# A change to a kernel

A Trainium2 kernel in raw Bass. Each change is traced through the code before it is run; then its result is given, and at the end why.

## The inputs

From the reference program:

~~~python
kernel_name = 'mk_gnn_ffn_d1_gnn_r8_9b30be'
~~~

The reference program's inputs, by name, type and shape:

~~~text
x: float32 [1250, 512]
src: int32 [21250]
dst: int32 [21250]
edge_attr_64: float32 [21250, 64]
L0_gnn_W1: float32 [1088, 512]
L0_gnn_b1: float32 [512]
L0_gnn_W2: float32 [512, 512]
L0_gnn_b2: float32 [512]
L0_gnn_W3: float32 [1024, 512]
L0_gnn_b3: float32 [512]
L0_gnn_W4: float32 [512, 512]
L0_gnn_b4: float32 [512]
L0_gnn_gamma: float32 [512]
L0_gnn_beta: float32 [512]
L0_ffn_Wq: float32 [512, 1024]
L0_ffn_bq: float32 [1024]
L0_ffn_keys: float32 [8, 2, 256, 64]
L0_ffn_w_down: float32 [65536, 512]
L0_ffn_w_up: float32 [65536, 512]
~~~

## The kernel

This version passes the check below. Parts that the changes do not touch are left out, as marked.

~~~python
import concourse.bass as bass
from concourse import mybir
# ... lines 3 to 9 stand in the diff
    AX = mybir.AxisListType.X
    NODES, D = x.shape
    EC, EDGES = ea_t.shape
    R = src_cols.shape[0]
    NT = NODES // R
    ET = EDGES // R
    KC = D // 128
    HEADS, TOPK = 8, 8
    HALF = keys_t.shape[0] // 2
    NKEYS = keys_t.shape[1] // HEADS
    PICKS = HEADS * TOPK
    CPT = ET // NT
    EPS = 1e-5
# ... lines 23 to 28 stand in the diff
    with ctx:
        def sb(name, shape, dt=f32):
            return ctx.enter_context(nc.sbuf_tensor(name, shape, dt))
        def sem(name):
            return ctx.enter_context(nc.semaphore(name))
        def sems(name, n):
            return [sem(f"{name}{k}") for k in range(n)]
        def static(i):
            return isinstance(i, int)
        def need(eng, s, value):
            if not isinstance(value, int) or value > 0:
                eng.wait_ge(s, value)
        def wait_alone(eng, s, value):
            need(eng, s, value)
            if not isinstance(value, int):
                eng.sem_inc(passed, 1)
        P_d = nc.dram_tensor("P_d", (NODES, D), f32, kind="Internal").ap()
# ... lines 46 to 53 stand in the diff
        srcc = sb("srcc", [R, ET], i32)
        dsti = sb("dsti", [R, ET], i32)
        dstf = sb("dstf", [R, ET])
        sidx = sb("sidx", [R, ET], i32)
        dummy = sb("dummy_row", [R, 1])
        ones = sb("ones", [R, 128])
# ... lines 60 to 62 left out
        eps = sb("eps", [128, 1])
        ln2 = sb("ln2", [128, 1])
        b1b, b2b, b3b, b4b = (sb(n, [128, D]) for n in ("b1b", "b2b", "b3b", "b4b"))
        gab, beb = sb("gab", [128, D]), sb("beb", [128, D])
        bqc = sb("bqc", [128, HEADS])
        iota8 = sb("iota8", [R, TOPK])
        w1a = sb("w1a", [128, 2 * KC, D])
# ... lines 70 to 76 stand in the diff
        w3a, w4 = w1a[:, 0:KC, :], w1a[:, KC:2 * KC, :]
        def carve(at, rows, *dims):
            n = 1
            for d in dims:
                n *= d
            v = wide[0:rows, at:at + n]
            if len(dims) == 2:
                v = v.rearrange("p (a b) -> p a b", a=dims[0])
            elif len(dims) == 3:
                v = v.rearrange("p (a b c) -> p a b c", a=dims[0], b=dims[1])
            return v, at + n
        c_in, c_w1, c_w3, c_cst, c_cst2 = sem("c_in"), sem("c_w1"), sem("c_w3"), sem("c_cst"), sem("c_cst2")
        passed = sem("passed")
        c_idx, c_wlate = sem("c_idx"), sem("c_wlate")
        n_x, n_row = sems("n_x", 2), sems("n_row", 2)
        n_stat, n_mv, n_lv, n_rs, n_xn = (sem(n) for n in ("n_stat", "n_mv", "n_lv", "n_rs", "n_xn"))
        n_T, n_xt, n_mm, n_ev, n_evp = (sem(n) for n in ("n_T", "n_xt", "n_mm", "n_ev", "n_evp"))
        n_dc, n_dup, n_dd, n_m, n_sx = (sem(n) for n in ("n_dc", "n_dup", "n_dd", "n_m", "n_sx"))
        n_cs, n_any, n_sh = sem("n_cs"), sem("n_any"), sem("n_sh")
        n_st, n_sto, n_zero = sems("n_st", 2), sems("n_sto", 2), sem("n_zero")
        at = 0
        xt, at = carve(at, R, 2, D)
        xn, at = carve(at, R, 2, D)
        xnT, at = carve(at, 128, 2, KC, 128)
        pqr, at = carve(at, R, 2, 3, D)
        zero, at = carve(at, R, D)
        rows0, at = carve(at, 128, 2, CPT * R)
        rows0 = rows0.bitcast(i32)
        st, at = carve(at, R, 2, 6)
        mv, at = carve(at, R, 2, 2)
        lv, at = carve(at, R, 2, 2)
        dc, at = carve(at, R, CPT)
# ... lines 109 to 115 stand in the diff
            @block.sync
            def _(sp):
                for dst_, src_ in ((srcc, src_cols), (dsti, dst_cols)):
                    sp.dma_start(dst_[:, :], src_).then_inc(c_idx, 16)
                sp.dma_start(w1a[:, :, :], W1[0:2 * D, :].rearrange("(k p) n -> p k n", p=128)).then_inc(c_w1, 16)
                sp.dma_start(w3x[:, :, :], W3[0:D, :].rearrange("(k p) n -> p k n", p=128)).then_inc(c_w1, 16)
                def step(c, i):
                    if c < NT or not static(i):
                        need(sp, n_xn, c + 2 * i - 1)
                        sp.dma_start(xt[:, c % 2, :], rows_of(x, c + 2 * i)).then_inc(n_x[c % 2], 16)
                        need(sp, n_dup, (c + 2 * i - 1) * CPT)
                        sp.dma_start(rows0[:, c % 2, :],
                                     dst_row[0:1, bass.ds((c + 2 * i) * (CPT * R), CPT * R)]
                                     .to_broadcast([128, CPT * R])).then_inc(n_row[c % 2], 16)
                    t = c - 2
                    if t >= 0:
                        sp.wait_ge(n_ev, 2 * (t + 2 * i) + 2)
                        sp.wait_ge(n_evp, t + 2 * i + 1)
                        for k, table in enumerate((P_d, Q_d, R_d)):
                            sp.dma_start(rows_of(table, t + 2 * i), pqr[:, t % 2, k, :]).then_inc(n_st[t % 2], 16)
# ... lines 136 to 142 left out
                for k in range(2):
                    sp.wait_ge(n_st[k], 48 * (NT // 2))
# ... lines 145 to 151 stand in the diff
                pool.memset(before[:, :], 1.0).then_inc(c_cst, 1)
                pool.wait_ge(c_cst, 2)
                pool.affine_select(out=ident[:, :], in_=ident[:, :], compare_op=ALU.not_equal, fill=1.0,
                                   base=0, pattern=[[-1, 128]], channel_multiplier=1).then_inc(c_cst, 1)
                pool.affine_select(out=before[:, :], in_=before[:, :], compare_op=ALU.is_gt, fill=0.0,
                                   base=0, pattern=[[-1, 128]], channel_multiplier=1).then_inc(c_cst, 1)
                pool.iota(dummy[:, :], [[0, 1]], base=NODES, channel_multiplier=1,
                          allow_small_or_imprecise_dtypes=True).then_inc(c_cst, 1)
                pool.iota(iota8[:, :], [[1, TOPK]], base=0, channel_multiplier=0,
                          allow_small_or_imprecise_dtypes=True).then_inc(c_cst, 1)
                pool.memset(eps[:, :], EPS).then_inc(c_cst, 1)
                pool.memset(ln2[:, :], LN2).then_inc(c_cst, 1)
                pool.memset(zero[:, :], 0.0).then_inc(c_cst, 1)
                pool.memset(ones[:, :], 1.0).then_inc(c_cst, 1)
            @block.scalar
            def _(act):
# ... lines 168 to 212 left out
            def _(dve):
# ... lines 214 to 266 left out
            def _(pe):
                pe.wait_ge(c_cst, 10)
                def step(c, i):
                    if c < NT or not static(i):
# ... lines 271 to 273 left out
                        for k in range(KC):
                            last = pe.transpose(banks[c % 2][:, 128 * k:128 * k + R],
# ... lines 276 to 278 left out
                    if t >= 0:
# ... lines 280 to 282 left out
                        for m in range(3):
                            for k in range(KC):
                                w = w1a[:, m * KC + k, :] if m < 2 else w3x[:, k, :]
                                last = pe.matmul(banks[2 + 3 * (t % 2) + m][0:R, :], xnT[:, t % 2, k, 0:R], w,
# ... lines 287 to 305 left out
        e_u, e_c, e_v, e_ln, e_r, e_h = (sem(n) for n in ("e_u", "e_c", "e_v", "e_ln", "e_r", "e_h"))
        e_hT, e_ms, e_ix, e_sc, e_sci = sem("e_hT"), sem("e_ms"), sem("e_ix"), sems("e_sc", 2), sem("e_sci")
        e_dcol = sem("e_dcol")
        at = 0
        G, at = carve(at, R, 4, 2, D)
        X, at = carve(at, R, 4, 2 * D)
        U, at = carve(at, R, 2, 2 * D)
        V, at = carve(at, R, 2, 2 * D)
        H, at = carve(at, R, 4, 2 * D)
        hT, at = carve(at, 128, 2, KC, 128)
        sel, at = carve(at, R, 2, R)
        ea, at = carve(at, EC, 2, 2 * R)
        rowb, at = carve(at, 128, 2, 2 * R)
        rowb = rowb.bitcast(i32)
        gix, at = carve(at, R, 4, 2)
        gix = gix.bitcast(i32)
        six, at = carve(at, R, 4, 1)
# ... lines 323 to 329 stand in the diff
        def span(c, i):
            if not static(i):
                return 0, 2 * D
            return (0 if c < ET else D), (2 * D if c >= LAG else D)
        def run(eng, step, first=0, last=ET + 9):
# ... lines 335 to 341 left out
        def edges(plain):
            HS = 4 if plain else 2
            with nc.Block() as block:
                @block.sync
                def _(sp):
                    def load(g, j):
                        if g < ET // 2:
                            need(sp, e_E, 2 * (g + 2 * j) - 2)
                            sp.dma_start(ea[:, g % 2, :], ea_t[:, bass.ds((g + 2 * j) * (2 * R), 2 * R)])\
                              .then_inc(e_ea[g % 2], 16)
                        q = -1 if plain else g - 3
                        if q >= 0:
                            need(sp, e_sel, 2 * (q + 2 * j) - 2)
                            sp.dma_start(rowb[:, q % 2, :],
                                         dst_row[0:1, bass.ds((q + 2 * j) * (2 * R), 2 * R)].to_broadcast([128, 2 * R]))\
                              .then_inc(e_row[q % 2], 16)
# ... lines 358 to 365 left out
                def _(pool):
# ... lines 367 to 398 left out
                def _(act):
# ... lines 400 to 482 left out
                def _(pe):
                    def step(c, i):
                        n = c + 4 * i
                        if in_range(c - 4, i):
# ... lines 487 to 489 left out
                            for k in range(KC):
                                last = pe.transpose(Tb[t % 2][:, 128 * k:128 * k + R],
# ... lines 492 to 506 left out
                        if in_range(c - 5, i):
# ... lines 508 to 510 left out
                            for k in range(KC):
                                last = pe.matmul(Wb[t % 2][0:R, :], hT[:, t % 2, k, 0:R], w2[:, k, :],
                                                 start=(k == 0), stop=(k == KC - 1))
                            last.then_inc(e_W2, 1)
                    run(pe, step)
        two_of_a_node = nc.values_load(shared[:, :], min_val=0, max_val=1)
        with nc.If(two_of_a_node == 0):
# ... lines 518 to 742 stand in the diff
            nonlocal at2
            v = spare2[:, at2:at2 + n]
            at2 += n
            return v if dt is f32 else v.bitcast(dt)
        top = small(2 * PICKS).rearrange("p (h a k) -> p h a k", h=HEADS, a=2)
# ... lines 748 to 760 left out
        inner = small(2 * TOPK).rearrange("p (s k) -> p s k", s=2)
        vals = small(2 * TOPK).rearrange("p (s k) -> p s k", s=2)
        spare3 = w3x[0:R, :, :].rearrange("p k n -> p (k n)")
        dg = spare3[:, 0:8 * 128].rearrange("p (s n) -> p s n", s=8)
        comb = spare3[:, 2 * D:3 * D]
# ... lines 766 to 865 stand in the diff
                H3 = [R, HEADS, TOPK, TOPK]
                comb4 = comb.rearrange("p (h i j) -> p h i j", h=HEADS, i=TOPK)
                eq4 = eq.rearrange("p (h i j) -> p h i j", h=HEADS, i=TOPK)
                def finish(tq, s):
                    n = [0]
                    def link(ins):
                        n[0] += 1
                        ins.then_inc(f_fin, 1)
                        wait_alone(dve, f_fin, tq * FIN + n[0])
                    dve.wait_ge(f_top, tq * HEADS + HEADS)
# ... lines 876 to 878 left out
                    for h in range(HEADS):
                        last = dve.max(out=best[:, h, :], in_=comb[:, 64 * h:64 * (h + 1)])
                    last.then_inc(f_m2, 1)
                    wait_alone(dve, f_m2, tq + 1)
                    link(dve.tensor_tensor(ex, best, best[:, :, 0:1].to_broadcast([R, HEADS, TOPK]), ALU.subtract))
                    for h in range(HEADS):
                        last = dve.max_index(pos[:, h, :], best[:, h, :], comb[:, 64 * h:64 * (h + 1)])
# ... lines 886 to 893 left out
                    dve.scalar_tensor_tensor(idx[:, s, :], hi_f.rearrange("p h k -> p (h k)"), float(NKEYS),
                                             lo_f.rearrange("p h k -> p (h k)"), ALU.mult, ALU.add).then_inc(f_idx, 1)
                    dve.wait_ge(f_e, tq + 1)
                    link(dve.tensor_reduce(es, ex, AX, ALU.add))
                    dve.reciprocal(er, es).then_inc(f_rc, 1)
                    dve.wait_ge(f_rc, tq + 1)
                    dve.tensor_tensor(prob[:, s], ex, er.unsqueeze(2).to_broadcast([R, HEADS, TOPK]), ALU.mult)\
# ... lines 901 to 911 stand in the diff
                            j = h * TOPK + k
# ... lines 913 to 993 stand in the diff
    from concourse import mybir as mb
    from concourse.bass_utils import run_bass_kernel_spmd
    a = {k: np.asarray(v) for k, v in inputs.items()}
    rows = 125
    src, dst, ea = a["src"], a["dst"], a["edge_attr_64"]
    keys = a["L0_ffn_keys"]
# ... lines 1000 to 1022 left out
~~~

## The check

Each version is built for the chip and then run in the instruction-level simulator with its race detector on. The run must end, and the outputs must be finite and agree with the reference within bounds. A version can fail by a data race, a semaphore race, a deadlock, NaN or inf, wrong values, a read of memory that it has not written, or a refusal by the build. The simulator fills memory that was never written with NaN and refuses most reads of bytes that still belong to an earlier tile. The race detector takes semaphore waits and drains, with what follows from them, as order. Queue order serves between TensorE's matmuls and transposes, except in the row-tile case below; on another engine it does not order a compute instruction's write after an earlier compute instruction's read, whatever the distance. It also counts as data races, when nothing orders them, two engines on one PSUM bank and 32-partition quadrant, reads included; two matmuls from different row tiles of one tiling mode into one bank and quadrant; and two Pool instructions in which different Q7 cores both read or both write the same 16 partitions, the cores being counted from each operand's start partition. A wait on an engine's compute instruction covers its earlier compute instructions. Most reads of SBUF or PSUM bytes last written under another tensor's name are refused, padding included.

## Change 1, to the kernel above

~~~diff
--- before.py
+++ after.py
@@ -3,7 +3,7 @@
 from contextlib import ExitStack
 def gnn_peer_kernel(nc, x, src_cols, dst_cols, dst_row, ea_t, W1, b1, W2, b2, W3, b3, W4, b4,
                     gamma, beta, Wq, bq_cols, keys_t, w_du, out):
-    f32, bf16 = mybir.dt.float32, mybir.dt.bfloat16
+    f32 = mybir.dt.float32
     i32, u32 = mybir.dt.int32, mybir.dt.uint32
     ALU = mybir.AluOpType
     ACT = mybir.ActivationFunctionType
@@ -23,6 +23,7 @@
     LN2 = 0.6931471805599453
     ACT_TABLES = "natural_log_exp_and_others"
     UMAX = 1e9
+    WIDE = 28960
     RING = 16
     assert NT * R == NODES and ET * R == EDGES and CPT * NT == ET and NT % 2 == 0
     ctx = ExitStack()
@@ -46,8 +47,6 @@
         Q_d = nc.dram_tensor("Q_d", (NODES, D), f32, kind="Internal").ap()
         R_d = nc.dram_tensor("R_d", (NODES, D), f32, kind="Internal").ap()
         xn_d = nc.dram_tensor("xn_d", (NODES, D), f32, kind="Internal").ap()
-        x2_d = nc.dram_tensor("x2_d", (NODES, D), f32, kind="Internal").ap()
-        xf_d = nc.dram_tensor("xf_d", (NODES, D), f32, kind="Internal").ap()
         agg_d = [nc.dram_tensor(f"agg{k}_d", (NODES + R, D), f32, kind="Internal").ap() for k in range(2)]
         ident = sb("ident", [128, 128])
         before = sb("before", [128, 128])
@@ -70,7 +69,7 @@
         w1c = sb("w1c", [EC, D])
         w2 = sb("w2", [128, KC, D])
         w3x = sb("w3x", [128, KC, D])
-        wide = sb("wide", [128, 20480])
+        wide = sb("wide", [128, WIDE])
         wq = sb("wq", [128, KC, HEADS * 128])
         keys = sb("keys", [128, HEADS * NKEYS])
         banks = [ctx.enter_context(nc.psum_tensor(f"bank{k}", [128, 512], f32)) for k in range(8)]
@@ -109,7 +108,7 @@
         dd, at = carve(at, R, CPT)
         mm, at = carve(at, R, CPT)
         hit, at = carve(at, R, 4, R)
-        assert at <= 20480
+        assert at <= WIDE
         def rows_of(table, t):
             return table[bass.ds(t * R, R), :]
         with nc.Block() as block:
@@ -145,7 +144,8 @@
                 sp.wait_ge(n_mm, NT)
                 sp.dma_start(w3a, W3[D:2 * D, :].rearrange("(k p) n -> p k n", p=128)).then_inc(c_wlate, 16)
                 sp.dma_start(w4, W4.rearrange("(k p) n -> p k n", p=128)).then_inc(c_wlate, 16)
-                sp.wait_ge(c_wlate, 32)
+                sp.dma_start(wq[:, :, :], Wq.rearrange("(k p) n -> p k n", p=128)).then_inc(c_wlate, 16)
+                sp.dma_start(keys[:, :], keys_t).then_inc(c_wlate, 16)
             @block.gpsimd
             def _(pool):
                 pool.memset(ident[:, :], 0.0).then_inc(c_cst, 1)
@@ -323,7 +323,7 @@
         six = six.bitcast(i32)
         dcol, at = carve(at, R, 2, 1)
         msum = H[:, 2:4].rearrange("p s (a n) -> p (s a) n", a=2)
-        assert at <= 20480
+        assert at <= WIDE
         Eb, Tb, Wb, Sb = banks[0:2], banks[2:4], banks[4:6], banks[6:8]
         def in_range(c, i, lo=0, hi=ET):
             return not static(i) or lo <= c < hi
@@ -518,225 +518,39 @@
             edges(True)
         with nc.Else():
             edges(False)
-        m_in, m_in2, m_wq = sems("m_in", 2), sems("m_in2", 2), sem("m_wq")
+        m_in, m_in2 = sem("m_in"), sem("m_in2")
         m_ag, m_T, m_aT, m_3, m_x = (sem(n) for n in ("m_ag", "m_T", "m_aT", "m_3", "m_x"))
         m_u, m_c, m_v, m_ln, m_r, m_h = (sem(n) for n in ("m_u", "m_c", "m_v", "m_ln", "m_r", "m_h"))
         m_T2, m_hT, m_4, m_y1, m_y = (sem(n) for n in ("m_T2", "m_hT", "m_4", "m_y1", "m_y"))
-        m_s, m_mv, m_lv, m_rs, m_ch, m_o = (sem(n) for n in ("m_s", "m_mv", "m_lv", "m_rs", "m_ch", "m_o"))
-        m_st = sems("m_st", 2)
-        at = 0
-        A, at = carve(at, R, 2, 3, D)
-        XN, at = carve(at, R, 2, 2, D)
-        AG, at = carve(at, R, 2, D)
-        aT, at = carve(at, 128, 2, KC, 128)
-        MX, at = carve(at, R, 4, D)
-        MU, at = carve(at, R, 2, D)
-        MV, at = carve(at, R, 2, D)
-        MH, at = carve(at, R, 2, D)
-        hT3, at = carve(at, 128, 2, KC, 128)
-        Y, at = carve(at, R, 2, D)
-        XO, at = carve(at, R, 2, 2, D)
-        sty, at = carve(at, R, 2, 6)
-        mvy, at = carve(at, R, 2, 2)
-        lvy, at = carve(at, R, 2, 2)
-        assert at <= 20480
-        def run3(eng, step, last=NT + 3):
-            for n in range(4):
-                step(n, 0)
-            with eng.Fori(0, (NT - 4) // 2) as i:
-                step(4, i)
-                step(5, i)
-            for n in range(NT, last):
-                step(n, 0)
-        with nc.Block() as block:
-            @block.sync
-            def _(sp):
-                sp.dma_start(wq[:, :, :], Wq.rearrange("(k p) n -> p k n", p=128)).then_inc(m_wq, 16)
-                sp.dma_start(keys[:, :], keys_t).then_inc(m_wq, 16)
-                def step(c, i):
-                    n = c + 2 * i
-                    if in_range(c, i, 0, NT):
-                        s = c % 2
-                        need(sp, m_ag, n - 1)
-                        need(sp, m_x, n - 1)
-                        for k, table in enumerate((agg_d[0], agg_d[1], R_d)):
-                            sp.dma_start(A[:, s, k, :], rows_of(table, n)).then_inc(m_in[s], 16)
-                    if in_range(c - 1, i, 0, NT):
-                        s = (c - 1) % 2
-                        need(sp, m_o, n - 2)
-                        sp.dma_start(XN[:, s, 0, :], rows_of(xn_d, n - 1)).then_inc(m_in2[s], 16)
-                        sp.dma_start(XN[:, s, 1, :], rows_of(x, n - 1)).then_inc(m_in2[s], 16)
-                run3(sp, step)
-                sp.wait_ge(m_wq, 32)
-            @block.gpsimd
-            def _(pool):
-                def step(c, i):
-                    if in_range(c - 3, i, 0, NT):
-                        t = c - 3
-                        pool.wait_ge(m_o, c + 2 * i - 2)
-                        for k, table in enumerate((x2_d, xf_d)):
-                            pool.dma_start(rows_of(table, t + 2 * i), XO[:, t % 2, k, :]).then_inc(m_st[t % 2], 16)
-                run3(pool, step)
-                for k in range(2):
-                    pool.wait_ge(m_st[k], 32 * (NT // 2))
-            @block.scalar
-            def _(act):
-                act.preload_act_table_set(ACT_TABLES)
-                def step(c, i):
-                    n = c + 2 * i
-                    if in_range(c - 3, i, 0, NT):
-                        s = (c - 3) % 2
-                        act.wait_ge(m_mv, 2 * n - 5)
-                        act.activation(lvy[:, s, 0:1], mvy[:, s, 1:2], ACT.Ln, bias=eps[0:R, :]).then_inc(m_lv, 1)
-                        act.wait_ge(m_lv, 2 * n - 5)
-                        act.activation(lvy[:, s, 1:2], lvy[:, s, 0:1], ACT.Exp, scale=-0.5).then_inc(m_rs, 1)
-                    if in_range(c - 1, i, 0, NT):
-                        s = (c - 1) % 2
-                        act.wait_ge(m_x, n)
-                        act.activation(MU[:, s, :], MX[:, s, :], ACT.Exp).then_inc(m_u, 1)
-                    if in_range(c, i, 0, NT):
-                        s = c % 2
-                        act.wait_ge(m_T, n + 1)
-                        need(act, m_3, n - 1)
-                        act.activation(aT[:, s, :, 0:R],
-                                       banks[s][:, :].rearrange("p (k r) -> p k r", k=KC)[:, :, 0:R],
-                                       ACT.Copy).then_inc(m_aT, 1)
-                    if in_range(c - 1, i, 0, NT):
-                        s = (c - 1) % 2
-                        act.wait_ge(m_v, n)
-                        act.activation(MV[:, s, :], MV[:, s, :], ACT.Ln, bias=1.0).then_inc(m_ln, 1)
-                        act.wait_ge(m_ln, n)
-                        act.activation(MV[:, s, :], MV[:, s, :], ACT.Exp, bias=ln2[0:R, :], scale=-1.0).then_inc(m_r, 1)
-                    if in_range(c - 2, i, 0, NT):
-                        s = (c - 2) % 2
-                        act.wait_ge(m_T2, n - 1)
-                        need(act, m_4, n - 3)
-                        act.activation(hT3[:, s, :, 0:R],
-                                       banks[4 + s][:, :].rearrange("p (k r) -> p k r", k=KC)[:, :, 0:R],
-                                       ACT.Copy).then_inc(m_hT, 1)
-                    if in_range(c - 3, i, 0, NT):
-                        s = (c - 3) % 2
-                        act.wait_ge(m_mv, 2 * n - 4)
-                        act.activation(lvy[:, s, 0:1], mvy[:, s, 1:2], ACT.Ln, bias=eps[0:R, :]).then_inc(m_lv, 1)
-                        act.wait_ge(m_lv, 2 * n - 4)
-                        act.activation(lvy[:, s, 1:2], lvy[:, s, 0:1], ACT.Exp, scale=-0.5).then_inc(m_rs, 1)
-                run3(act, step)
-            @block.vector
-            def _(dve):
-                def step(c, i):
-                    n = c + 2 * i
-                    if in_range(c, i, 0, NT):
-                        s = c % 2
-                        dve.wait_ge(m_in[s], 48 * (c // 2 + i + 1))
-                        need(dve, m_T, n - 1)
-                        dve.tensor_tensor(AG[:, s, :], A[:, s, 0, :], A[:, s, 1, :], ALU.add).then_inc(m_ag, 1)
-                    if in_range(c - 3, i, 0, NT):
-                        s = (c - 3) % 2
-                        dve.wait_ge(m_y, n - 2)
-                        dve.bn_stats(sty[:, s, :], Y[:, s, :]).then_inc(m_s, 1)
-                        wait_alone(dve, m_s, 2 * n - 5)
-                        dve.bn_aggr(mvy[:, s, :], sty[:, s, :]).then_inc(m_mv, 1)
-                    if in_range(c - 1, i, 0, NT):
-                        s = (c - 1) % 2
-                        dve.wait_ge(m_u, n)
-                        dve.tensor_scalar(MU[:, s, :], MU[:, s, :], UMAX, 1.0, ALU.min, ALU.add).then_inc(m_c, 1)
-                        dve.wait_ge(m_c, n)
-                        dve.tensor_tensor(MV[:, s, :], MU[:, s, :], MU[:, s, :], ALU.mult).then_inc(m_v, 1)
-                    if in_range(c - 3, i, 0, NT):
-                        s = (c - 3) % 2
-                        q = 4 * (n - 3)
-                        x2 = XO[:, s, 0, :]
-                        dve.wait_ge(m_rs, 2 * n - 5)
-                        need(dve, m_st[s], 32 * ((c - 3) // 2 + i))
-                        dve.tensor_scalar(x2, Y[:, s, :], mvy[:, s, 0:1], lvy[:, s, 1:2],
-                                          ALU.subtract, ALU.mult).then_inc(m_ch, 1)
-                        dve.wait_ge(m_ch, q + 1)
-                        dve.tensor_tensor(x2, x2, gab[0:R, :], ALU.mult).then_inc(m_ch, 1)
-                        dve.wait_ge(m_ch, q + 2)
-                        dve.tensor_tensor(x2, x2, beb[0:R, :], ALU.add).then_inc(m_ch, 1)
-                        dve.wait_ge(m_ch, q + 3)
-                        dve.tensor_tensor(x2, x2, XN[:, s, 1, :], ALU.add).then_inc(m_ch, 1)
-                        dve.wait_ge(m_ch, q + 4)
-                        dve.bn_stats(sty[:, s, :], x2).then_inc(m_s, 1)
-                        wait_alone(dve, m_s, 2 * n - 4)
-                        dve.bn_aggr(mvy[:, s, :], sty[:, s, :]).then_inc(m_mv, 1)
-                    if in_range(c - 1, i, 0, NT):
-                        s = (c - 1) % 2
-                        dve.wait_ge(m_r, n)
-                        need(dve, m_T2, n - 2)
-                        dve.scalar_tensor_tensor(MH[:, s, :], MV[:, s, :], 1.0, MX[:, s, :],
-                                                 ALU.subtract, ALU.mult, reverse0=True).then_inc(m_h, 1)
-                    if in_range(c, i, 0, NT):
-                        s = c % 2
-                        dve.wait_ge(m_3, n + 1)
-                        dve.tensor_tensor(MX[:, s, :], banks[2 + s][0:R, :], A[:, s, 2, :], ALU.add).then_inc(m_x, 1)
-                    if in_range(c - 3, i, 0, NT):
-                        s = (c - 3) % 2
-                        dve.wait_ge(m_rs, 2 * n - 4)
-                        dve.tensor_scalar(XO[:, s, 1, :], XO[:, s, 0, :], mvy[:, s, 0:1], lvy[:, s, 1:2],
-                                          ALU.subtract, ALU.mult).then_inc(m_o, 1)
-                    if in_range(c - 2, i, 0, NT):
-                        s = (c - 2) % 2
-                        dve.wait_ge(m_in2[s], 32 * ((c - 2) // 2 + i + 1))
-                        dve.wait_ge(m_4, n - 1)
-                        dve.tensor_tensor(Y[:, s, :], banks[6 + s][0:R, :], XN[:, s, 0, :], ALU.add).then_inc(m_y1, 1)
-                        dve.wait_ge(m_y1, n - 1)
-                        dve.tensor_tensor(Y[:, s, :], Y[:, s, :], b4b[0:R, :], ALU.add).then_inc(m_y, 1)
-                run3(dve, step)
-            @block.tensor
-            def _(pe):
-                def step(c, i):
-                    n = c + 2 * i
-                    if in_range(c - 2, i, 0, NT):
-                        s = (c - 2) % 2
-                        pe.wait_ge(m_h, n - 1)
-                        need(pe, m_hT, n - 3)
-                        for k in range(KC):
-                            last = pe.transpose(banks[4 + s][:, 128 * k:128 * k + R],
-                                                MH[:, s, 128 * k:128 * (k + 1)], ident[0:R, 0:R])
-                        last.then_inc(m_T2, 1)
-                    if in_range(c, i, 0, NT):
-                        s = c % 2
-                        pe.wait_ge(m_ag, n + 1)
-                        need(pe, m_aT, n - 1)
-                        for k in range(KC):
-                            last = pe.transpose(banks[s][:, 128 * k:128 * k + R],
-                                                AG[:, s, 128 * k:128 * (k + 1)], ident[0:R, 0:R])
-                        last.then_inc(m_T, 1)
-                    if in_range(c - 2, i, 0, NT):
-                        s = (c - 2) % 2
-                        pe.wait_ge(m_hT, n - 1)
-                        need(pe, m_y1, n - 3)
-                        for k in range(KC):
-                            last = pe.matmul(banks[6 + s][0:R, :], hT3[:, s, k, 0:R], w4[:, k, :],
-                                             start=(k == 0), stop=(k == KC - 1))
-                        last.then_inc(m_4, 1)
-                    if in_range(c, i, 0, NT):
-                        s = c % 2
-                        pe.wait_ge(m_aT, n + 1)
-                        need(pe, m_x, n - 1)
-                        for k in range(KC):
-                            last = pe.matmul(banks[2 + s][0:R, :], aT[:, s, k, 0:R], w3a[:, k, :],
-                                             start=(k == 0), stop=(k == KC - 1))
-                        last.then_inc(m_3, 1)
-                run3(pe, step)
-        f_xq, f_x, f_x2, f_w, f_out = sem("f_xq"), sems("f_x", 2), sems("f_x2", 2), sems("f_w", RING), sems("f_out", 2)
+        m_s, m_mv, m_lv, m_rs, m_ch, m_xf = (sem(n) for n in ("m_s", "m_mv", "m_lv", "m_rs", "m_ch", "m_xf"))
+        f_w, f_out = sems("f_w", RING), sems("f_out", 2)
         f_T, f_xT, f_q, f_qs, f_s = (sem(n) for n in ("f_T", "f_xT", "f_q", "f_qs", "f_s"))
         f_m, f_top, f_fin, f_e, f_idx = (sem(n) for n in ("f_m", "f_top", "f_fin", "f_e", "f_idx"))
         f_in, f_val, f_dg, f_pe, f_o = (sem(n) for n in ("f_in", "f_val", "f_dg", "f_pe", "f_o"))
-        f_m2, f_rc, f_prob = sem("f_m2"), sem("f_rc"), sem("f_prob")
-        NW = RING * 2 * D
-        ring = wide[0:R, 0:NW].rearrange("p (j n) -> p j n", j=RING)
-        at = NW
-        xq, at = carve(at, R, D)
+        f_m2, f_rc, f_prob, f_xc, f_xr = (sem(n) for n in ("f_m2", "f_rc", "f_prob", "f_xc", "f_xr"))
+        at = 0
+        ring, at = carve(at, R, RING, 2 * D)
+        A, at = carve(at, R, 3, D)
+        XN, at = carve(at, R, 2, D)
+        AG, at = carve(at, R, D)
+        aT, at = carve(at, 128, KC, 128)
+        MX, at = carve(at, R, D)
+        MU, at = carve(at, R, D)
+        MV, at = carve(at, R, D)
+        MH, at = carve(at, R, D)
+        hT3, at = carve(at, 128, KC, 128)
+        Y, at = carve(at, R, D)
+        x2n, at = carve(at, R, D)
+        xfn, at = carve(at, R, D)
         xqT, at = carve(at, 128, KC, 128)
         qh, at = carve(at, 128, 2, 128)
-        obuf, at = carve(at, R, 2, D)
-        assert at <= 20480
-        spare = w1a[0:R, :, :].rearrange("p k n -> p (k n)")
-        xc = spare[:, 0:2 * D].rearrange("p (s n) -> p s n", s=2)
-        xr = spare[:, 2 * D:4 * D].rearrange("p (s n) -> p s n", s=2)
-        junk = spare[:, 4 * D:8 * D].rearrange("p (s n) -> p s n", s=4)
+        xc, at = carve(at, R, 2, D)
+        xr, at = carve(at, R, 2, D)
+        sty, at = carve(at, R, 6)
+        mvy, at = carve(at, R, 2)
+        lvy, at = carve(at, R, 2)
+        junk, at = carve(at, R, 4, D)
+        assert at <= WIDE
         spare2 = w2[0:R, :, :].rearrange("p k n -> p (k n)")
         at2 = 0
         def small(n, dt=f32):
@@ -766,100 +580,201 @@
         eq = spare3[:, 3 * D:4 * D]
         FIN = 11
         DSLOTS = 8
+        q_bank = (banks[7], banks[4])
+        s_bank = banks[5:7]
+        by_chunk = lambda bank: bank[:, :].rearrange("p (k r) -> p k r", k=KC)[:, :, 0:R]
+        def run_tiles(eng, tile):
+            tile(0, 0, True, True)
+            tile(1, 0, True, True)
+            with eng.Fori(1, NT // 2 - 1) as i:
+                tile(0, i, True, True)
+                tile(1, i, True, True)
+            tile(0, NT // 2 - 1, True, False)
+            tile(1, NT // 2 - 1, False, False)
         with nc.Block() as block:
             @block.sync
             def _(sp):
-                sp.dma_start(xq, rows_of(xf_d, 0)).then_inc(f_xq, 16)
-                sp.wait_ge(f_T, 1)
-                sp.dma_start(xq, rows_of(xf_d, 1)).then_inc(f_xq, 16)
-                for s in range(2):
-                    sp.dma_start(xc[:, s, :], rows_of(xf_d, s)).then_inc(f_x[s], 16)
-                    sp.dma_start(xr[:, s, :], rows_of(x2_d, s)).then_inc(f_x2[s], 16)
-                def tile(s, t, more):
-                    if more:
-                        sp.wait_ge(f_T, t + 2)
-                        sp.dma_start(xq, rows_of(xf_d, t + 2)).then_inc(f_xq, 16)
+                def load(u):
+                    need(sp, m_ag, u)
+                    need(sp, m_x, u)
+                    for k, table in enumerate((agg_d[0], agg_d[1], R_d)):
+                        sp.dma_start(A[:, k, :], rows_of(table, u)).then_inc(m_in, 16)
+                    need(sp, m_ch, 4 * u)
+                    for k, table in enumerate((xn_d, x)):
+                        sp.dma_start(XN[:, k, :], rows_of(table, u)).then_inc(m_in2, 16)
+                load(0)
+                load(1)
+                def tile(s, i, look, node):
+                    t = 2 * i + s
+                    if node:
+                        load(t + 2)
                     sp.wait_ge(f_o, t + 1)
-                    sp.dma_start(rows_of(out, t), obuf[:, s, :]).then_inc(f_out[s], 16)
-                with sp.Fori(0, NT // 2 - 1) as i:
-                    for s in range(2):
-                        t = 2 * i + s
-                        tile(s, t, True)
-                        sp.dma_start(xc[:, s, :], rows_of(xf_d, t + 2)).then_inc(f_x[s], 16)
-                        sp.dma_start(xr[:, s, :], rows_of(x2_d, t + 2)).then_inc(f_x2[s], 16)
-                tile(0, NT - 2, False)
-                tile(1, NT - 1, False)
+                    sp.dma_start(rows_of(out, t), xr[:, s, :]).then_inc(f_out[s], 16)
+                run_tiles(sp, tile)
                 for s in range(2):
                     sp.wait_ge(f_out[s], 16 * (NT // 2))
             @block.gpsimd
             def _(pool):
-                def tile(s, t, more):
+                def tile(s, i, look, node):
+                    t = 2 * i + s
                     wait_alone(pool, f_idx, t + 1)
                     for j in range(PICKS):
                         k = j % RING
-                        if not isinstance(t, int) or t * PICKS + j >= RING:
+                        if not static(t) or t * PICKS + j >= RING:
                             wait_alone(pool, f_pe, t * PICKS + j - RING + 1)
                         pool.indirect_dma_start(
                             out=ring[:, k, :], out_offset=None, in_=w_du,
                             in_offset=bass.IndirectOffsetOnAxis(ap=idx[:, s, j:j + 1], axis=0),
                             bounds_check=NKEYS * NKEYS - 1, oob_is_err=True).then_inc(f_w[k], 16)
-                tile(0, 0, True)
-                tile(1, 1, True)
-                with pool.Fori(1, NT // 2) as i:
-                    tile(0, 2 * i, True)
-                    tile(1, 2 * i + 1, True)
+                run_tiles(pool, tile)
             @block.scalar
             def _(act):
                 act.preload_act_table_set(ACT_TABLES)
+                def node_agg(u):
+                    act.wait_ge(m_T, u + 1)
+                    need(act, m_3, u)
+                    act.activation(aT[:, :, 0:R], by_chunk(banks[2]), ACT.Copy).then_inc(m_aT, 1)
+                def node_exp(u):
+                    act.wait_ge(m_x, u + 1)
+                    act.activation(MU, MX, ACT.Exp).then_inc(m_u, 1)
+                def node_log(u):
+                    act.wait_ge(m_c, u + 1)
+                    need(act, m_h, u)
+                    act.activation(MV, MU, ACT.Square).then_inc(m_v, 1)
+                    act.wait_ge(m_v, u + 1)
+                    act.activation(MV, MV, ACT.Ln, bias=1.0).then_inc(m_ln, 1)
+                    act.wait_ge(m_ln, u + 1)
+                    act.activation(MV, MV, ACT.Exp, bias=ln2[0:R, :], scale=-1.0).then_inc(m_r, 1)
+                def node_h(u):
+                    act.wait_ge(m_T2, u + 1)
+                    need(act, m_4, u)
+                    act.activation(hT3[:, :, 0:R], by_chunk(banks[2]), ACT.Copy).then_inc(m_hT, 1)
+                def node_norm(u, m):
+                    act.wait_ge(m_mv, 2 * u + m + 1)
+                    act.activation(lvy[:, 0:1], mvy[:, 1:2], ACT.Ln, bias=eps[0:R, :]).then_inc(m_lv, 1)
+                    act.wait_ge(m_lv, 2 * u + m + 1)
+                    act.activation(lvy[:, 1:2], lvy[:, 0:1], ACT.Exp, scale=-0.5).then_inc(m_rs, 1)
                 def look_up_head(tq, h):
                     q = tq * HEADS + h
                     act.wait_ge(f_q, q + 1)
-                    need(act, f_s, q - 1) if isinstance(q, int) else act.wait_ge(f_s, q - 1)
-                    act.activation(qh[:, h % 2, 0:R], banks[3][:, 0:R], ACT.Identity,
+                    need(act, f_s, q - 1)
+                    act.activation(qh[:, h % 2, 0:R], q_bank[h % 2][:, 0:R], ACT.Identity,
                                    bias=bqc[:, h:h + 1]).then_inc(f_qs, 1)
                 def transposed(tq):
                     act.wait_ge(f_T, tq + 1)
-                    act.activation(xqT[:, :, 0:R],
-                                   banks[2][:, :].rearrange("p (k r) -> p k r", k=KC)[:, :, 0:R],
-                                   ACT.Copy).then_inc(f_xT, 1)
+                    act.activation(xqT[:, :, 0:R], by_chunk(banks[4]), ACT.Copy).then_inc(f_xT, 1)
+                def keep_xf(tq, s):
+                    act.wait_ge(m_xf, tq + 1)
+                    need(act, f_in, (tq - 1) * PICKS)
+                    act.activation(xc[:, s, :], xfn, ACT.Copy).then_inc(f_xc, 1)
+                def keep_x2(tq, s, stored):
+                    need(act, f_out[s], 16 * stored)
+                    act.activation(xr[:, s, :], x2n, ACT.Copy).then_inc(f_xr, 1)
                 def exps(tq):
                     act.wait_ge(f_fin, tq * FIN + 2)
                     act.activation(ex, ex, ACT.Exp).then_inc(f_e, 1)
+                def node_all(u):
+                    node_agg(u)
+                    node_exp(u)
+                    node_log(u)
+                    node_h(u)
+                    node_norm(u, 0)
+                    node_norm(u, 1)
+                node_all(0)
                 transposed(0)
                 for h in range(HEADS):
                     look_up_head(0, h)
+                    if h == 2:
+                        keep_xf(0, 0)
+                    if h == 4:
+                        keep_x2(0, 0, 0)
                 exps(0)
-                def tile(s, t, more):
-                    if more:
-                        transposed(t + 1)
+                node_all(1)
+                def tile(s, i, look, node):
+                    t = 2 * i + s
                     for h in range(HEADS):
-                        if more and h < 4:
+                        if look and h == 0:
+                            transposed(t + 1)
+                            keep_xf(t + 1, 1 - s)
+                        if node and h == 1:
+                            node_agg(t + 2)
+                        if look and h < 4:
                             look_up_head(t + 1, 2 * h)
                             look_up_head(t + 1, 2 * h + 1)
+                        if look and h == 2:
+                            keep_x2(t + 1, 1 - s, i + s)
+                        if node:
+                            if h == 2:
+                                node_exp(t + 2)
+                            if h == 3:
+                                node_log(t + 2)
+                            if h == 4:
+                                node_h(t + 2)
+                            if h in (5, 6):
+                                node_norm(t + 2, h - 5)
                         act.wait_ge(f_val, t * HEADS + h + 1)
                         for k in range(TOPK):
                             j = h * TOPK + k
-                            if not isinstance(t, int) or t * PICKS + j >= DSLOTS:
+                            if not static(t) or t * PICKS + j >= DSLOTS:
                                 act.wait_ge(f_pe, t * PICKS + j - DSLOTS + 1)
                             act.activation(dg[:, j % DSLOTS, 0:R], ident[0:R, 0:R], ACT.Copy,
                                            scale=vals[:, h % 2, k:k + 1]).then_inc(f_dg, 1)
-                        if more and h == 4:
+                        if look and h == 4:
                             exps(t + 1)
-                tile(0, 0, True)
-                with act.Fori(0, NT // 2 - 1) as i:
-                    tile(1, 2 * i + 1, True)
-                    tile(0, 2 * i + 2, True)
-                tile(1, NT - 1, False)
+                run_tiles(act, tile)
             @block.vector
             def _(dve):
+                def node_sum(u):
+                    dve.wait_ge(m_in, 48 * (u + 1))
+                    need(dve, m_T, u)
+                    dve.tensor_tensor(AG, A[:, 0, :], A[:, 1, :], ALU.add).then_inc(m_ag, 1)
+                def node_x(u):
+                    dve.wait_ge(m_3, u + 1)
+                    dve.tensor_tensor(MX, banks[3][0:R, :], A[:, 2, :], ALU.add).then_inc(m_x, 1)
+                def node_clamp(u):
+                    dve.wait_ge(m_u, u + 1)
+                    dve.tensor_scalar(MU, MU, UMAX, 1.0, ALU.min, ALU.add).then_inc(m_c, 1)
+                def node_mish(u):
+                    dve.wait_ge(m_r, u + 1)
+                    need(dve, m_T2, u)
+                    dve.scalar_tensor_tensor(MH, MV, 1.0, MX, ALU.subtract, ALU.mult, reverse0=True).then_inc(m_h, 1)
+                def node_y(u):
+                    dve.wait_ge(m_in2, 32 * (u + 1))
+                    dve.wait_ge(m_4, u + 1)
+                    dve.tensor_tensor(Y, banks[3][0:R, :], XN[:, 0, :], ALU.add).then_inc(m_y1, 1)
+                    dve.wait_ge(m_y1, u + 1)
+                    dve.tensor_tensor(Y, Y, b4b[0:R, :], ALU.add).then_inc(m_y, 1)
+                    dve.wait_ge(m_y, u + 1)
+                    dve.bn_stats(sty, Y).then_inc(m_s, 1)
+                    wait_alone(dve, m_s, 2 * u + 1)
+                    dve.bn_aggr(mvy, sty).then_inc(m_mv, 1)
+                def node_x2(u):
+                    dve.wait_ge(m_rs, 2 * u + 1)
+                    need(dve, f_xr, u)
+                    dve.tensor_scalar(x2n, Y, mvy[:, 0:1], lvy[:, 1:2], ALU.subtract, ALU.mult).then_inc(m_ch, 1)
+                    for k, other in enumerate((gab[0:R, :], beb[0:R, :], XN[:, 1, :])):
+                        dve.wait_ge(m_ch, 4 * u + 1 + k)
+                        dve.tensor_tensor(x2n, x2n, other, ALU.add if k else ALU.mult).then_inc(m_ch, 1)
+                    dve.wait_ge(m_ch, 4 * u + 4)
+                    dve.bn_stats(sty, x2n).then_inc(m_s, 1)
+                    wait_alone(dve, m_s, 2 * u + 2)
+                    dve.bn_aggr(mvy, sty).then_inc(m_mv, 1)
+                def node_xf(u):
+                    dve.wait_ge(m_rs, 2 * u + 2)
+                    need(dve, f_T, u)
+                    need(dve, f_xc, u)
+                    dve.tensor_scalar(xfn, x2n, mvy[:, 0:1], lvy[:, 1:2], ALU.subtract, ALU.mult).then_inc(m_xf, 1)
+                def node_all(u):
+                    for part in (node_sum, node_x, node_clamp, node_mish, node_y, node_x2, node_xf):
+                        part(u)
                 def look_up_head(tq, h):
                     q = tq * HEADS + h
                     wait_alone(dve, f_s, q + 1)
                     for a in range(2):
-                        sc = banks[4 + 2 * (h % 2) + a][0:R, 0:NKEYS]
+                        sc = s_bank[h % 2][0:R, NKEYS * a:NKEYS * (a + 1)]
                         dve.max(out=top[:, h, a, :], in_=sc).then_inc(f_m, 1)
                     for a in range(2):
-                        sc = banks[4 + 2 * (h % 2) + a][0:R, 0:NKEYS]
+                        sc = s_bank[h % 2][0:R, NKEYS * a:NKEYS * (a + 1)]
                         wait_alone(dve, f_m, 2 * q + a + 1)
                         last = dve.max_index(topi[:, h, a, :], top[:, h, a, :], sc)
                     last.then_inc(f_top, 1)
@@ -901,11 +816,14 @@
                        .then_inc(f_prob, 1)
                     assert n[0] == FIN
                 dve.wait_ge(c_cst, 10)
+                node_all(0)
                 for h in range(HEADS):
                     look_up_head(0, h)
                 finish(0, 0)
-                def tile(s, t, more, i):
-                    dve.wait_ge(f_x[s], 16 * (i + 1))
+                node_all(1)
+                def tile(s, i, look, node):
+                    t = 2 * i + s
+                    dve.wait_ge(f_xc, t + 1)
                     dve.wait_ge(f_prob, t + 1)
                     for h in range(HEADS):
                         for k in range(TOPK):
@@ -913,81 +831,108 @@
                             dve.wait_ge(f_w[j % RING], 16 * (t * (PICKS // RING) + j // RING + 1))
                             need(dve, f_in, t * PICKS + j - 3)
                             dve.scalar_tensor_tensor(junk[:, j % 4, :], ring[:, j % RING, 0:D], 1.0, xc[:, s, :],
-                                                            ALU.mult, ALU.mult, accum_out=inner[:, h % 2, k:k + 1])\
+                                                     ALU.mult, ALU.mult, accum_out=inner[:, h % 2, k:k + 1])\
                                .then_inc(f_in, 1)
                         dve.wait_ge(f_in, t * PICKS + (h + 1) * TOPK)
-                        if not isinstance(t, int) or t * HEADS + h >= 2:
+                        if not static(t) or t * HEADS + h >= 2:
                             dve.wait_ge(f_dg, (t * HEADS + h - 1) * TOPK)
                         dve.scalar_tensor_tensor(vals[:, h % 2, :], inner[:, h % 2, :], 0.0, prob[:, s, h, :],
                                                  ALU.max, ALU.mult).then_inc(f_val, 1)
-                        if more and h < 4:
+                        if look and h < 4:
                             look_up_head(t + 1, 2 * h)
                             look_up_head(t + 1, 2 * h + 1)
-                        if more and h == 4:
+                        if node and h < 7:
+                            (node_sum, node_x, node_clamp, node_mish, node_y, node_x2, node_xf)[h](t + 2)
+                        if look and h == 4:
                             finish(t + 1, 1 - s)
-                    dve.wait_ge(f_x2[s], 16 * (i + 1))
+                    dve.wait_ge(f_xr, t + 1)
                     dve.wait_ge(f_pe, (t + 1) * PICKS)
-                    if not isinstance(i, int) or i > 0:
-                        dve.wait_ge(f_out[s], 16 * i)
-                    dve.tensor_tensor(obuf[:, s, :], banks[s][0:R, :], xr[:, s, :], ALU.add).then_inc(f_o, 1)
-                tile(0, 0, True, 0)
-                with dve.Fori(0, NT // 2 - 1) as i:
-                    tile(1, 2 * i + 1, True, i)
-                    tile(0, 2 * i + 2, True, i + 1)
-                tile(1, NT - 1, False, NT // 2 - 1)
+                    dve.tensor_tensor(xr[:, s, :], banks[s][0:R, :], xr[:, s, :], ALU.add).then_inc(f_o, 1)
+                run_tiles(dve, tile)
             @block.tensor
             def _(pe):
+                def transposes(bank, rows):
+                    for k in range(KC):
+                        last = pe.transpose(bank[:, 128 * k:128 * k + R], rows[:, 128 * k:128 * (k + 1)],
+                                            ident[0:R, 0:R])
+                    return last
+                def products(bank, cols, w):
+                    for k in range(KC):
+                        last = pe.matmul(bank[0:R, :], cols[:, k, 0:R], w[:, k, :], start=(k == 0), stop=(k == KC - 1))
+                    return last
+                def node_T(u):
+                    pe.wait_ge(m_ag, u + 1)
+                    need(pe, m_hT, u)
+                    transposes(banks[2], AG).then_inc(m_T, 1)
+                def node_w3(u):
+                    pe.wait_ge(m_aT, u + 1)
+                    need(pe, m_y1, u)
+                    products(banks[3], aT, w3a).then_inc(m_3, 1)
+                def node_T2(u):
+                    pe.wait_ge(m_h, u + 1)
+                    pe.wait_ge(m_aT, u + 1)
+                    transposes(banks[2], MH).then_inc(m_T2, 1)
+                def node_w4(u):
+                    pe.wait_ge(m_hT, u + 1)
+                    pe.wait_ge(m_x, u + 1)
+                    products(banks[3], hT3, w4).then_inc(m_4, 1)
+                def node_all(u):
+                    for part in (node_T, node_w3, node_T2, node_w4):
+                        part(u)
                 def transposed(tq):
-                    pe.wait_ge(f_xq, 16 * (tq + 1))
-                    for k in range(KC):
-                        last = pe.transpose(banks[2][:, 128 * k:128 * k + R], xq[:, 128 * k:128 * (k + 1)],
-                                            ident[0:R, 0:R])
-                    last.then_inc(f_T, 1)
+                    pe.wait_ge(m_xf, tq + 1)
+                    need(pe, f_qs, tq * HEADS)
+                    transposes(banks[4], xfn).then_inc(f_T, 1)
                 def queries(tq, h):
                     q = tq * HEADS + h
                     pe.wait_ge(f_xT, tq + 1)
-                    if not isinstance(q, int) or q > 0:
-                        pe.wait_ge(f_qs, q)
+                    need(pe, f_qs, q - 1)
                     for k in range(KC):
-                        last = pe.matmul(banks[3][:, 0:R], wq[:, k, 128 * h:128 * (h + 1)], xqT[:, k, 0:R],
+                        last = pe.matmul(q_bank[h % 2][:, 0:R], wq[:, k, 128 * h:128 * (h + 1)], xqT[:, k, 0:R],
                                          start=(k == 0), stop=(k == KC - 1))
                     last.then_inc(f_q, 1)
                 def scores(tq, h):
                     q = tq * HEADS + h
                     pe.wait_ge(f_qs, q + 1)
-                    if not isinstance(q, int) or q > 1:
-                        pe.wait_ge(f_top, q - 1)
+                    need(pe, f_top, q - 1)
                     for a in range(2):
                         half = slice(HALF * a, HALF * (a + 1))
-                        last = pe.matmul(banks[4 + 2 * (h % 2) + a][0:R, 0:NKEYS], qh[half, h % 2, 0:R],
+                        last = pe.matmul(s_bank[h % 2][0:R, NKEYS * a:NKEYS * (a + 1)], qh[half, h % 2, 0:R],
                                          keys[half, NKEYS * h:NKEYS * (h + 1)], start=True, stop=True)
                     last.then_inc(f_s, 1)
+                pe.wait_ge(c_wlate, 64)
+                node_all(0)
                 transposed(0)
+                queries(0, 0)
                 for h in range(HEADS):
-                    queries(0, h)
+                    if h + 1 < HEADS:
+                        queries(0, h + 1)
                     scores(0, h)
-                def tile(s, t, more):
-                    if more:
-                        transposed(t + 1)
+                node_all(1)
+                def tile(s, i, look, node):
+                    t = 2 * i + s
                     for h in range(HEADS):
-                        if more and h < 4:
-                            for g in (2 * h, 2 * h + 1):
-                                queries(t + 1, g)
-                                scores(t + 1, g)
+                        if look and h == 0:
+                            transposed(t + 1)
+                        if node and h == 1:
+                            node_T(t + 2)
+                        if look and h < 4:
+                            for part in (queries, scores):
+                                part(t + 1, 2 * h)
+                                part(t + 1, 2 * h + 1)
+                        if node and h == 1:
+                            node_w3(t + 2)
+                        if node and h == 4:
+                            node_T2(t + 2)
+                            node_w4(t + 2)
                         for k in range(TOPK):
                             j = h * TOPK + k
                             pe.wait_ge(f_dg, t * PICKS + j + 1)
-                            if j == 0 and (not isinstance(t, int) or t >= 2):
-                                pe.wait_ge(f_o, t - 1)
+                            if j == 0:
+                                need(pe, f_o, t - 1)
                             pe.matmul(banks[s][0:R, :], dg[:, j % DSLOTS, 0:R], ring[:, j % RING, D:2 * D],
                                       start=(j == 0), stop=(j == PICKS - 1)).then_inc(f_pe, 1)
-                tile(0, 0, True)
-                tile(1, 1, True)
-                with pe.Fori(1, NT // 2 - 1) as i:
-                    tile(0, 2 * i, True)
-                    tile(1, 2 * i + 1, True)
-                tile(0, NT - 2, True)
-                tile(1, NT - 1, False)
+                run_tiles(pe, tile)
 def kernel(**inputs):
     import numpy as np
     import concourse.bacc as bacc
~~~

### Trace

1. Hunks, in order.
   - `bf16` dropped; `WIDE = 28960` added; `x2_d`, `xf_d` removed; `wide` grows from 20480 columns.
   - Block 1, sync: `wq` and `keys` loads join `c_wlate`; `sp.wait_ge(c_wlate, 32)` goes.
   - The separate node block (`m_wq`, `m_o`, `m_st`, `run3`) is removed; its work becomes `node_*` parts in the last block, single buffered.
   - Carving of `wide` is redone; `xc`, `xr`, `junk` leave `w1a`.
   - Banks are reassigned: 0 and 1 for outputs, 2 and 3 for node work, 4 and 7 for queries (4 also for the transpose), `s_bank = banks[5:7]` for scores.
   - `run_tiles` sets one tile order; sync, gpsimd, scalar, vector and tensor bodies are rewritten around it.

2. Space. One bank holds 512 fp32 and a row product of D columns fills it, so D is at most 512; `transposes` fills four 128-column chunks, giving KC = 4. The carve: ring 16384, A 1536 (17920), XN 1024 (18944), AG and aT 1024 (19968), MX to MH 2048 (22016), hT3 512 (22528), Y, x2n, xfn 1536 (24064), xqT 512, qh 256 (24832), xc and xr 2048 (26880), sty, mvy, lvy 10, junk 2048, total 28938. The assert against 28960 holds. `wide` is now 115840 bytes per partition. With w1a 16 KiB, w1c 2, w2 8, w3x 8, wq 16, keys at most 8 and six bias rows 12, the sum is about 183 KiB, far from about 208 KiB usable.

3. Late weights. Does dropping the wait leave `w3a`, `w4`, `wq`, `keys` unordered? Four DMAs add 64 to `c_wlate`. Only matmuls read them, and `pe.wait_ge(c_wlate, 64)` stands before `node_all(0)`. The overwritten halves of `w1a` are guarded by `sp.wait_ge(n_mm, NT)`. `w1a` is no longer scratch, so w3a and w4 survive through the last tile. Closed.

4. Node loads. `load(1)` waits `m_ag` 1, `m_x` 1 before writing A, and `m_ch` 4 before XN. The readers of A are `node_sum` and `node_x`; those of XN are `node_y` and the fourth `m_ch` instruction. `load(t+2)` in tile t waits `m_ag` t+2 and `m_ch` 4(t+2), so only one load is in flight and 48(u+1), 32(u+1) are met by exactly the right increments. Closed.

5. Tile counts. `run_tiles` gives tiles 0 and 1, the loop for i from 1 to NT/2-2, then NT-2 and NT-1. The last `node` call is t = NT-3, loading node NT-1; the last `look` is t = NT-2. All nodes are covered once.

6. Does the interleaving of tile 0 block? At h = 0, PE transposes xfn of tile 1 (m_xf 2 from `node_all(1)`), does queries and scores for heads 0 and 1. DVE sends f_val, looks up both, does `node_sum(2)`. At h = 1, PE `node_T(2)` takes that m_ag, ACT `node_agg(2)` answers, PE `node_w3`, DVE `node_x`. ACT does exp at h = 2 and log at h = 3, and DVE does clamp at 2 and mish at 3; PE `node_T2` at h = 4 takes m_h, ACT `node_h` at h = 4 gives m_hT, and DVE `node_y` at h = 4 takes m_4. `finish` then takes f_e from `exps` at the end of ACT's h = 4. No cycle. `keep_x2(t+1, 1-s, i+s)` asks for 16(i+s) on the other slot: at t = 1 it asks `f_out[0]` for 16, the store of tile 0. Closed.

7. Banks 2 and 3. `node_T` waits `m_hT` u, `node_T2` waits `m_aT` u+1; `node_w3` waits `m_y1` u, `node_w4` waits `m_x` u+1. Every ACT or DVE read precedes the next write. Closed.

8. Banks 4 and 7. Query q waits `f_qs` q-1, so q-2 in the same bank has been read. `transposed(tq)` waits `f_qs` 8tq, and query 1 waits `f_xT`, so bank 4 alternates safely. The `qh` slots are guarded by `f_s` q-1.

9. Banks 5 and 6. The new write is
   `pe.matmul(s_bank[h % 2][0:R, NKEYS * a:NKEYS * (a + 1)], qh[half, h % 2, 0:R], keys[half, ...], start=True, stop=True)`.
   `keys` has 128 partitions and is filled from `keys_t`, so HALF = 64. For a = 0 the operands lie on partitions 0 to 63, for a = 1 on 64 to 127. The Trainium skill's matmul page takes the row tile from where the operands start in SBUF: row tiles 0 and 64, same tiling mode. Both outputs begin at partition 0 and cover rows 0 to R-1, hence the same quadrants. For h = 0 both go to bank 5: columns 0 to NKEYS-1 and NKEYS to 2·NKEYS-1.
   Is something between them? The waits `f_qs` q+1 and `f_top` q-1 precede the inner loop; inside there is only `half` and the matmul, and `f_s` is incremented by the last one. Nothing waits on the first matmul.
   Does queue order suffice? The check grants TensorE queue order except across row tiles, and names this pair a data race. The Trainium skill's PSUM page agrees: different row tiles may not access one bank at once, software must separate them, and disjoint columns do not help.
   The removed form used `banks[4 + 2 * (h % 2) + a]`, one bank per half, which kept the two apart. This pair is met on every head, first at `scores(0, 0)`.

10. Could the second `start=True` hurt values? It clears bits over the bank, not data, and each half is a single matmul, so the stored scores would be kept apart from the collision. DVE reads wait `f_s` q+1, and rewriting waits `f_top` q-1. Nothing else there.

11. Remaining places. `xr` is updated in place with `wait f_xr` and stored after `f_o`; the next write waits `f_out`. `xfn` is rewritten after `f_T` u and `f_xc` u; `x2n` after `f_xr` u. `xc[1-s]` is rewritten after `f_in` reaches the end of tile t-1. All closed.

12. Weighing. The one fault found is the pair of score matmuls from row tiles 0 and 64 into one bank with no semaphore between them. It is in the code on every schedule and occurs before tile 0's main work. No deadlock, space or stale-read fault comes earlier. The forecast is a data race reported on PSUM bank 5 in the first `scores` call.

Verdict before the run: it fails with a data race (chance of passing: 3 in 100).

### Result

The version failed with a data race.

~~~text
PsumBankConflict: PSUM bank conflict (core 0): PE WRITE(bank5) and the earlier PE WRITE(bank5) both use PSUM bank 5, partitions 0-31, and nothing orders them: the earlier instruction is PE instruction #1720 and engine PE is only synchronized with PE instructions through #1715. PSUM collision: two Tensor Engine matmuls from different row tiles (stationary operands at SBUF partitions 0 and 64, tiling mode 64x128) write the same PSUM bank quadrant (partitions 0-124 and 0-124) without ordering. The PE array runs different row tiles of one tiling mode concurrently; on trn2 this is NRT error 1004 (PSUM_COLLISION) at 4 or more fp32 columns per matmul and silently wrong sums at 1-2 columns.
Prior Instruction I-10351 :  PE Matmult wait:S[f_qs]>=1 out=[dt.float32@bank5_set:[[512, 125], [1, 256]]] in=[dt.float32@keys_set:[[2048, 64], [1, 256]], dt.float32@wide_set+24576:[[28960, 64], [1, 125]]] start_tensor_calc=True stop_tensor_calc=True tile_size=(64, 128) tile_position=(0, 0) 
Current Instruction I-10352 :  PE Matmult out=[dt.float32@bank5_set+256:[[512, 125], [1, 256]]] in=[dt.float32@keys_set+131072:[[2048, 64], [1, 256]], dt.float32@wide_set+1878016:[[28960, 64], [1, 125]]] start_tensor_calc=True stop_tensor_calc=True tile_size=(64, 128) tile_position=(64, 0)  update:S[f_s]++1
~~~

## Trying a fix

Step 9 found this fault. Prior I-10351 (#1720, `tile_position=(0, 0)`) and current I-10352 (`tile_position=(64, 0)`, offset 256) are its two halves in bank 5. PE is synchronized only through #1715, so a repair can supply a completion wait between them; that also keeps two buffers.

~~~diff
--- before.py
+++ after.py
@@ -529,4 +529,5 @@
         f_in, f_val, f_dg, f_pe, f_o = (sem(n) for n in ("f_in", "f_val", "f_dg", "f_pe", "f_o"))
         f_m2, f_rc, f_prob, f_xc, f_xr = (sem(n) for n in ("f_m2", "f_rc", "f_prob", "f_xc", "f_xr"))
+        f_sh = sem("f_sh")
         at = 0
         ring, at = carve(at, R, RING, 2 * D)
@@ -898,7 +899,9 @@
                     for a in range(2):
                         half = slice(HALF * a, HALF * (a + 1))
+                        if a == 1:
+                            pe.wait_ge(f_sh, q + 1)
                         last = pe.matmul(s_bank[h % 2][0:R, NKEYS * a:NKEYS * (a + 1)], qh[half, h % 2, 0:R],
                                          keys[half, NKEYS * h:NKEYS * (h + 1)], start=True, stop=True)
-                    last.then_inc(f_s, 1)
+                        last.then_inc((f_sh, f_s)[a], 1)
                 pe.wait_ge(c_wlate, 64)
                 node_all(0)
~~~

The first half now raises `f_sh` on completion, and the second waits for q + 1, exactly one count per head. The first half does not depend on the second, so no deadlock arises; `f_s` still counts heads. Reuse of a bank stays behind `f_top`. One semaphore is added where the change removed more. A second fault hidden in the interleaved node work is the main remaining risk, but the recount of its waits finds none. Chance of passing: 86 in 100.

The patched version passed the check.

The pass confirms that the `f_sh` wait between the two halves satisfies the detector and that no second fault or deadlock shows in the simulator; the patched version was not run on a chip. The patch cures the fault: the second row tile now starts only after the first has completed. It gives up the overlap of those two matmuls and keeps the packed banks with both buffers. No other printed place needs mending.

## Why change 1 failed

The deciding rule is that different row tiles of one tiling mode may not write one PSUM bank and quadrant at once, and software must order them. It comes from the Trainium skill's PSUM page and the check. Before the change, `banks[4 + 2 * (h % 2) + a]` gave each half its own bank.

On a chip, that page records error 1004 from four columns per matmul, and here there are 256 (not run on a chip).

The trace in hindsight. The forecast was right, and step 9 decided it: row tiles 0 and 64, the same quadrants, and no wait between the two matmuls. In step 2 the carve recounts to 28938 of 28960, and the printed offset 24576 for `qh` agrees with its running total. Step 4 is exact for each semaphore taken alone: the `A` loads of nodes 1 and 2 may still overlap the `XN` loads of nodes 0 and 1, which count on another semaphore. The doubts about deadlock and the other banks (steps 6 to 8) were closed from printed lines, apart from the left-out links of `finish` that the wait `f_fin` in `exps` counts; the patched version, which changes only the order and the semaphores in `scores`, supports them in the simulator.

To carry over. When two matmuls write one PSUM bank, as after a change that packs two banks into one, check whether their operands lie in different row tiles of one tiling mode. If so, and if the outputs share a quadrant, one matmul must be ordered after the other has completed, by a semaphore wait, a drain or what follows from them, whatever columns they use; or each output must have its own bank.
